# Depthwise center matmuls on TensorE split into two 64-row halves that run in alternate PSUM banks, with a new per-third semaphore

A Trainium2 kernel in raw Bass, reviewed for correctness before it was run.

## The reference

~~~python
import numpy as np
import jax
import jax.numpy as jnp
def _softmax(x, axis=-1):
    return jax.nn.softmax(x, axis=axis)
def _gelu(x):
    return jax.nn.gelu(x, approximate=True)
def _silu(x):
    return jax.nn.silu(x)
def _sigmoid(x):
    return jax.nn.sigmoid(x)
def _layernorm(x, axis=-1, eps=1e-5):
    m = jnp.mean(x, axis=axis, keepdims=True)
    v = jnp.var(x, axis=axis, keepdims=True)
    return (x - m) / jnp.sqrt(v + eps)
def _scatter_add(tgt, idx, src, axis=0):
    return tgt.at[idx].add(src)
def _segment_sum(src, seg, n):
    return jax.ops.segment_sum(src, seg, n)
kernel_name = 'mk_conv_preact_d4_conv_nchw32_7b67e4'
def setup_inputs(seed: int = 0):
    np.random.seed(seed)
    _w = jnp.asarray
    def _rec_inputs():
        import jax
        import jax.numpy as jnp
        _gk = jax.random.key(seed)
        x = -0.0001329 + 0.9999 * jax.random.normal(jax.random.fold_in(_gk, 1), (8, 32, 384, 384), jnp.float32)
        return x
    x = _rec_inputs()
    def _L0_conv_setup():
        import jax, jax.numpy as jnp
        import numpy as np
        from jax import lax
        B, C, H, W = (16, 32, 384, 384)
        NK = 32
        K = 3
        HID = 128
        key = jax.random.key(seed)
        ks = jax.random.split(key, 5)
        x = jax.random.normal(ks[0], (B, C, H, W), dtype=jnp.float32)
        w1 = jax.random.normal(ks[1], (C, HID), dtype=jnp.float32) * (1.0 / np.sqrt(C))
        b1 = jnp.zeros((HID,), dtype=jnp.float32)
        w2 = jax.random.normal(ks[2], (HID, NK * K * K), dtype=jnp.float32) * (1.0 / np.sqrt(HID))
        b2 = jnp.zeros((NK * K * K,), dtype=jnp.float32)
        return {'x': x, 'w1': w1, 'b1': b1, 'w2': w2, 'b2': b2}
    _L0_conv_all = _L0_conv_setup()
    _L0_conv_in = {k: v for k, v in _L0_conv_all.items() if k in ('w1', 'b1', 'w2', 'b2', )}
    del _L0_conv_all
    def _L1_conv_setup():
        import jax, jax.numpy as jnp
        import numpy as np
        from jax import lax
        def ste_sign(t):
            return t + lax.stop_gradient(jnp.sign(t) - t)
        key = jax.random.key(seed)
        kx, kw = jax.random.split(key)
        x = jax.random.normal(kx, (8, 32, 384, 384), dtype=jnp.float32)
        W = jax.random.normal(kw, (32, 32, 3, 3), dtype=jnp.float32)
        return {'x': x, 'W': W}
    _L1_conv_all = _L1_conv_setup()
    _L1_conv_in = {k: v for k, v in _L1_conv_all.items() if k in ('W', )}
    del _L1_conv_all
    def _L2_conv_setup():
        import jax, jax.numpy as jnp
        import numpy as np
        from jax import lax
        B, C, H, W = (16, 32, 384, 384)
        NK = 32
        K = 3
        HID = 128
        key = jax.random.key(seed)
        ks = jax.random.split(key, 5)
        x = jax.random.normal(ks[0], (B, C, H, W), dtype=jnp.float32)
        w1 = jax.random.normal(ks[1], (C, HID), dtype=jnp.float32) * (1.0 / np.sqrt(C))
        b1 = jnp.zeros((HID,), dtype=jnp.float32)
        w2 = jax.random.normal(ks[2], (HID, NK * K * K), dtype=jnp.float32) * (1.0 / np.sqrt(HID))
        b2 = jnp.zeros((NK * K * K,), dtype=jnp.float32)
        return {'x': x, 'w1': w1, 'b1': b1, 'w2': w2, 'b2': b2}
    _L2_conv_all = _L2_conv_setup()
    _L2_conv_in = {k: v for k, v in _L2_conv_all.items() if k in ('w1', 'b1', 'w2', 'b2', )}
    del _L2_conv_all
    def _L3_conv_setup():
        import jax, jax.numpy as jnp
        import numpy as np
        from jax import lax
        B, C, H, W = (16, 32, 384, 384)
        NK = 32
        K = 3
        HID = 128
        key = jax.random.key(seed)
        ks = jax.random.split(key, 5)
        x = jax.random.normal(ks[0], (B, C, H, W), dtype=jnp.float32)
        w1 = jax.random.normal(ks[1], (C, HID), dtype=jnp.float32) * (1.0 / np.sqrt(C))
        b1 = jnp.zeros((HID,), dtype=jnp.float32)
        w2 = jax.random.normal(ks[2], (HID, NK * K * K), dtype=jnp.float32) * (1.0 / np.sqrt(HID))
        b2 = jnp.zeros((NK * K * K,), dtype=jnp.float32)
        return {'x': x, 'w1': w1, 'b1': b1, 'w2': w2, 'b2': b2}
    _L3_conv_all = _L3_conv_setup()
    _L3_conv_in = {k: v for k, v in _L3_conv_all.items() if k in ('w1', 'b1', 'w2', 'b2', )}
    del _L3_conv_all
    return {
        "x": x,
        "L0_conv_w1": _L0_conv_in["w1"],
        "L0_conv_b1": _L0_conv_in["b1"],
        "L0_conv_w2": _L0_conv_in["w2"],
        "L0_conv_b2": _L0_conv_in["b2"],
        "L1_conv_W": _L1_conv_in["W"],
        "L2_conv_w1": _L2_conv_in["w1"],
        "L2_conv_b1": _L2_conv_in["b1"],
        "L2_conv_w2": _L2_conv_in["w2"],
        "L2_conv_b2": _L2_conv_in["b2"],
        "L3_conv_w1": _L3_conv_in["w1"],
        "L3_conv_b1": _L3_conv_in["b1"],
        "L3_conv_w2": _L3_conv_in["w2"],
        "L3_conv_b2": _L3_conv_in["b2"],
    }
def reference(x, L0_conv_w1, L0_conv_b1, L0_conv_w2, L0_conv_b2, L1_conv_W, L2_conv_w1, L2_conv_b1, L2_conv_w2, L2_conv_b2, L3_conv_w1, L3_conv_b1, L3_conv_w2, L3_conv_b2):
    import jax
    import jax.numpy as jnp
    def _L0_conv_ref(x, w1, b1, w2, b2):
        import jax, jax.numpy as jnp
        import numpy as np
        from jax import lax
        B, C, H, W = (16, 32, 384, 384)
        NK = 32
        K = 3
        HID = 128
        b, c, h, w = x.shape
        pooled = x.mean(axis=(2, 3))
        hdn = jax.nn.relu(pooled @ w1 + b1)
        kernels = (hdn @ w2 + b2).reshape(b, NK, K, K)
        xg = x[:, :NK].reshape(1, b * NK, h, w)
        wgt = kernels.reshape(b * NK, 1, K, K)
        pad = K // 2
        out = lax.conv_general_dilated(xg, wgt, window_strides=(1, 1), padding=[(pad, pad), (pad, pad)], feature_group_count=b * NK, dimension_numbers=('NCHW', 'OIHW', 'NCHW'))
        return out.reshape(b, NK, h, w)
    def _L1_conv_ref(x, W):
        import jax, jax.numpy as jnp
        import numpy as np
        from jax import lax
        def ste_sign(t):
            return t + lax.stop_gradient(jnp.sign(t) - t)
        xb = ste_sign(x)
        wb = ste_sign(W)
        out = lax.conv_general_dilated(xb, wb, window_strides=(1, 1), padding=[(1, 1), (1, 1)], dimension_numbers=('NCHW', 'OIHW', 'NCHW'))
        return out
    def _L2_conv_ref(x, w1, b1, w2, b2):
        import jax, jax.numpy as jnp
        import numpy as np
        from jax import lax
        B, C, H, W = (16, 32, 384, 384)
        NK = 32
        K = 3
        HID = 128
        b, c, h, w = x.shape
        pooled = x.mean(axis=(2, 3))
        hdn = jax.nn.relu(pooled @ w1 + b1)
        kernels = (hdn @ w2 + b2).reshape(b, NK, K, K)
        xg = x[:, :NK].reshape(1, b * NK, h, w)
        wgt = kernels.reshape(b * NK, 1, K, K)
        pad = K // 2
        out = lax.conv_general_dilated(xg, wgt, window_strides=(1, 1), padding=[(pad, pad), (pad, pad)], feature_group_count=b * NK, dimension_numbers=('NCHW', 'OIHW', 'NCHW'))
        return out.reshape(b, NK, h, w)
    def _L3_conv_ref(x, w1, b1, w2, b2):
        import jax, jax.numpy as jnp
        import numpy as np
        from jax import lax
        B, C, H, W = (16, 32, 384, 384)
        NK = 32
        K = 3
        HID = 128
        b, c, h, w = x.shape
        pooled = x.mean(axis=(2, 3))
        hdn = jax.nn.relu(pooled @ w1 + b1)
        kernels = (hdn @ w2 + b2).reshape(b, NK, K, K)
        xg = x[:, :NK].reshape(1, b * NK, h, w)
        wgt = kernels.reshape(b * NK, 1, K, K)
        pad = K // 2
        out = lax.conv_general_dilated(xg, wgt, window_strides=(1, 1), padding=[(pad, pad), (pad, pad)], feature_group_count=b * NK, dimension_numbers=('NCHW', 'OIHW', 'NCHW'))
        return out.reshape(b, NK, h, w)
    def _gn(v, G=16, eps=1e-5):
        B_, C_, H_, W_ = v.shape
        g = v.reshape(B_, G, C_ // G, H_, W_)
        m = jnp.mean(g, axis=(2, 3, 4), keepdims=True)
        s = jnp.var(g, axis=(2, 3, 4), keepdims=True)
        return ((g - m) / jnp.sqrt(s + eps)).reshape(v.shape)
    def _ln_c(v, eps=1e-6):
        m = jnp.mean(v, axis=1, keepdims=True)
        s = jnp.var(v, axis=1, keepdims=True)
        return (v - m) / jnp.sqrt(s + eps)
    def _ln_t(v, eps=1e-5):
        m = jnp.mean(v, axis=-1, keepdims=True)
        s = jnp.var(v, axis=-1, keepdims=True)
        return (v - m) / jnp.sqrt(s + eps)
    def _to_tokens(v):
        B_, C_, H_, W_ = v.shape
        return v.reshape(B_, C_, H_ * W_).transpose(0, 2, 1)
    def _from_tokens(t, like):
        B_, C_, H_, W_ = like.shape
        return t.transpose(0, 2, 1).reshape(B_, C_, H_, W_)
    x = x + _L0_conv_ref(_gn(x), L0_conv_w1, L0_conv_b1, L0_conv_w2, L0_conv_b2)
    x = x + _L1_conv_ref(_gn(x), L1_conv_W)
    x = x + _L2_conv_ref(_gn(x), L2_conv_w1, L2_conv_b1, L2_conv_w2, L2_conv_b2)
    x = x + _L3_conv_ref(_gn(x), L3_conv_w1, L3_conv_b1, L3_conv_w2, L3_conv_b2)
    return x
_drawn_inputs = setup_inputs
def setup_inputs(seed=0):
    import zlib
    import numpy as np
    out = dict(_drawn_inputs(seed))
    spreads = {'L0_conv_b1': (0.0, 0.1),
     'L0_conv_b2': (0.0, 0.1),
     'L2_conv_b1': (0.0, 0.736),
     'L2_conv_b2': (0.0, 0.497),
     'L3_conv_b1': (0.0, 0.712),
     'L3_conv_b2': (0.0, 0.469)}
    factors = {'L2_conv_w1': 64.0, 'L2_conv_w2': 4.727, 'L3_conv_w1': 64.0, 'L3_conv_w2': 4.706}
    for name, (base, spread) in spreads.items():
        noise = np.random.default_rng([zlib.crc32(name.encode()), seed]).standard_normal(out[name].shape)
        drawn = base * np.exp(spread * noise) if base else spread * noise
        out[name] = jnp.asarray(drawn.astype(out[name].dtype))
    for name, factor in factors.items():
        out[name] = (out[name] * factor).astype(out[name].dtype)
    return out
~~~

## The kernel before

This version passed the check below.

Parts that the change does not touch are left out, as marked.

~~~python
from contextlib import ExitStack
import numpy as np
import concourse.bass as bass
from concourse import mybir
from concourse.alu_op_type import AluOpType as ALU
ACT = mybir.ActivationFunctionType
AX = mybir.AxisListType
F32 = mybir.dt.float32
F16 = mybir.dt.float16
F8 = mybir.dt.float8e4
U8 = mybir.dt.uint8
B, C, H, W = 8, 32, 384, 384
HID = 128
TAPS = 9
S = 16
R = 8
CH = 1
P = S * CH * R
HV = C // CH
G = H // R
WS = W // S
N = G * WS
THIRDS = 3
KN = N // THIRDS
LAYERS = 4
DENSE = 1
DEPTHWISE = [0, 2, 3]
ND = len(DEPTHWISE)
GN_EPS = 1e-5
PAIRS = C // 2
BATCH_PAIRS = 2
BATCHES = PAIRS // BATCH_PAIRS
BATCH_CH = 2 * BATCH_PAIRS
HALO_SLOTS = 3
W_CHUNKS = 2
TOP, BOTTOM, LEFT, RIGHT, CORNERS, ONES_ROW = 0, 16, 32, 40, 48, 52
HALF = P // 2
SP_COPIES = 8
POOL_COPIES = 8
SUBS = 32
WINDOWS = 6
WROWS = G // WINDOWS
WN = WROWS * WS
PITCH = WS + 1
PLANE = (WROWS + 2) * PITCH
STAGED = (G + 2) * PITCH
GROUPS = 4
D_SLOTS = 3
D_HALVES = 2
D_CH = C // D_HALVES
A_HALO = 0
A_W = A_HALO + HALO_SLOTS * BATCH_PAIRS * N * 4
A_JUNK = A_W + W_CHUNKS * (BATCH_CH + BATCH_PAIRS) * P * 4
A_STAGE = A_JUNK + N * 2
A_END = A_STAGE + 2 * (BATCH_CH * STAGED + 4)
SIGN_BYTES = SUBS * PLANE + 64
A_SIGN = 0
A_DSTAGE = A_SIGN + 2 * SIGN_BYTES
A_D = A_DSTAGE + SUBS * WN * 2
A_DENSE_END = A_D + D_SLOTS * D_CH * WN * 2
ARENA = max(A_END, A_DENSE_END)
STAGE_BYTES = BATCH_CH * STAGED + 4
C_ONES = 0
C_SEL = C_ONES + P
C_OUTSIDE = C_SEL + ND * P
C_INSIDE = C_OUTSIDE + 4
C_DENSE = C_INSIDE + 4
C_KEPT = C_DENSE + 16 * TAPS
C_MASKS = C_KEPT
M_TY, M_TX = 3 * R, 3 * P
MASKS = 2 * (M_TY + M_TX) + 1
C_ALL = C_MASKS + MASKS
def places():
    p = np.arange(P)
    center = [(q % R, q // R) for q in p]
    halo = {}
    for base in (0, HALF):
        for j in range(S):
            halo[base + TOP + j] = (-1, j)
# ... lines 80 to 86 left out
def shape_constants():
# ... lines 88 to 106 left out
    for p, place in halo.items():
        taps_masks(p, place, second)
    for base in (0, HALF):
        at = base + ONES_ROW
        cst[at, second:second + R] = 1.0
# ... lines 112 to 133 left out
        return [c for c in range(C) if c % BATCH_CH < 2] if s == 0 else list(range(C - 2))
    return list(range(C - 1)) if li == 2 else []
def dve_channels(s, li):
    return [c for c in range(C) if c not in act_channels(s, li)]
def stat_count(channels, s, li):
    return sum(len(channels(t, m)) for t in range(s + 1) for m in range(ND) if (t, m) <= (s, li))
def conv_preact_kernel(nc, x, w1, b1, w2, b2, w_dense, consts, out):
    ctx = ExitStack()
    with ctx:
        def sb(name, shape, dt):
            return ctx.enter_context(nc.sbuf_tensor(name, shape, dt))
        def sem(name):
            return ctx.enter_context(nc.semaphore(name))
        y = sb("y", [P, HV, N], F32)
        arena = sb("arena", [P, ARENA // 4], F32)
        cst = sb("cst", [P, C_KEPT], F32)
        masks = sb("masks", [P, MASKS], U8)
        w1_sb = sb("w1_sb", [HID, ND, C], F32)
        w2_sb = sb("w2_sb", [HID, ND, C * TAPS], F32)
        b1_sb = sb("b1_sb", [HID, ND], F32)
        b2_sb = sb("b2_sb", [P, C * TAPS], F32)
        wd_center = sb("wd_center", [P, P], F8)
        wd_side = sb("wd_side", [P, 2, 2, 3, 32], F8)
        mean = sb("mean", [P, C], F32)
        nvar = sb("nvar", [P, C], F32)
        gmean = sb("gmean", [P, C], F32)
        dev = sb("dev", [P, C], F32)
        spread = sb("spread", [P, C], F32)
        var = sb("var", [P, C], F32)
        std = sb("std", [P, C], F32)
        rstd = sb("rstd", [P, C], F32)
        newton = sb("newton", [P, C], F32)
        pooled = sb("pooled", [P, C], F32)
        fill = sb("fill", [P, 4, PAIRS], F32)
        hid_sum = sb("hid_sum", [HID, 1], F32)
        hidden = sb("hidden", [HID, P], F32)
        taps = sb("taps", [P, C, TAPS], F32)
        halo_taps = sb("halo_taps", [P, PAIRS, TAPS], F32)
        tap_sum = sb("tap_sum", [P, PAIRS], F32)
        shift = sb("shift", [P, PAIRS], F32)
        dense_stats = sb("dense_stats", [P, C, WINDOWS, 6], F32)
        sum0 = sb("sum0", [P, C], F32)
        neg_mean = sb("neg_mean", [P, PAIRS], F32)
        acc = ctx.enter_context(nc.psum_tensor("acc", [P, 8, 512], F32))
        signs = nc.dram_tensor("signs", [P, C, STAGED], F8, kind="Internal").ap()
        dense_out = nc.dram_tensor("dense_out", [WINDOWS, P, C, WN], F16, kind="Internal").ap()
        def part(start, size, dt):
            return arena[:, start // 4:(start + size) // 4].bitcast(dt)
        halo = arena[:, A_HALO // 4:A_W // 4].rearrange("p (k q n) -> p k q n", k=HALO_SLOTS, q=BATCH_PAIRS)
        w_all = arena[:, A_W // 4:A_JUNK // 4]
        w_center = w_all[:, 0:W_CHUNKS * BATCH_CH * P].rearrange("p (k c m) -> p k c m", k=W_CHUNKS, c=BATCH_CH)
        w_halo = w_all[:, W_CHUNKS * BATCH_CH * P:].rearrange("p (k q m) -> p k q m", k=W_CHUNKS, q=BATCH_PAIRS)
        junk = part(A_JUNK, 2 * N, F8).rearrange("p (k n) -> p k n", k=2)
        stage_bytes = part(A_STAGE, 2 * STAGE_BYTES, F8)
        stage = [stage_bytes[:, k * STAGE_BYTES:k * STAGE_BYTES + BATCH_CH * STAGED]
                 .rearrange("p (c g w) -> p c g w", c=BATCH_CH, w=PITCH) for k in range(2)]
        sign_in = [part(A_SIGN + k * SIGN_BYTES, SIGN_BYTES, F8) for k in range(2)]
        d_stage = part(A_DSTAGE, SUBS * WN * 2, F16).rearrange("p (u n) -> p u n", u=SUBS)
        d_in = part(A_D, D_SLOTS * D_CH * WN * 2, F16).rearrange("p (k c n) -> p k c n", k=D_SLOTS, c=D_CH)
        raw = dense_stats[:].rearrange("p c w s -> p (c w s)")[:, 0:C * TAPS]
        raw_masks = arena[:, A_STAGE // 4:A_STAGE // 4 + MASKS]
        ones = cst[:, C_ONES:C_ONES + P]
        ps_gmean = acc[:, 6, 0:C]
        ps_half = acc[:, 6, C:2 * C]
        ps_var = acc[:, 5, 0:C]
        ps_sign = acc[:, 6, 3 * C:3 * C + PAIRS]
        ps_taps = acc[:, 7, 0:C * TAPS]
        spread_c = acc[:, 7, C * TAPS:C * TAPS + BATCH_CH * 3 * R].rearrange("p (c x i) -> p c x i", x=3, i=R)
        spread_h = acc[:, 7, C * TAPS + BATCH_CH * 3 * R:C * TAPS + (BATCH_CH + BATCH_PAIRS) * 3 * R]\
            .rearrange("p (q x i) -> p q x i", x=3, i=R)
        params_in = sem("params_in")
        dense_in = sem("dense_in")
        cleared = sem("cleared")
        masks_ready = sem("masks_ready")
        setup_done = sem("setup_done")
        loaded = [sem(f"loaded{b}") for b in range(BATCHES)]
        stored = [sem(f"stored{b}") for b in range(BATCHES)]
        act_stat = sem("act_stat")
        dve_stat = sem("dve_stat")
        means_ready = sem("means_ready")
        spread_ready = sem("spread_ready")
        group_var_ready = sem("group_var_ready")
        var_ready = sem("var_ready")
        std_ready = sem("std_ready")
        fill_ready = sem("fill_ready")
        hidden_ready = sem("hidden_ready")
        taps_ready = sem("taps_ready")
        center_ready = sem("center_ready")
        halo_w_ready = sem("halo_w_ready")
        acc_full = [sem(f"acc_full{k}") for k in range(THIRDS)]
        acc_free = [sem(f"acc_free{k}") for k in range(THIRDS)]
        halo_sides = [sem(f"halo_sides{k}") for k in range(HALO_SLOTS)]
        halo_corners = [sem(f"halo_corners{k}") for k in range(HALO_SLOTS)]
        border_done = sem("border_done")
        ring_ready = sem("ring_ready")
        stage_clean = sem("stage_clean")
        sum0_ready = sem("sum0_ready")
        neg_sum_ready = sem("neg_sum_ready")
        neg_seen = sem("neg_seen")
        sign_ready = sem("sign_ready")
        sign_out = [sem(f"sign_out{k}") for k in range(2)]
        sign_loaded = [sem(f"sign_loaded{k}") for k in range(2)]
        dense_full = sem("dense_full")
        dense_seen = sem("dense_seen")
        d_written = [sem(f"d_written{k}") for k in range(2)]
        d_loaded = [sem(f"d_loaded{k}") for k in range(D_SLOTS)]
        d_added = sem("d_added")
        d_added_last = sem("d_added_last")
        dve_link = sem("dve_link")
        act_link = sem("act_link")
        pool_link = sem("pool_link")
        LINEAR = [(TOP, S, 7, R, -WS), (BOTTOM, S, 0, R, WS), (LEFT, R, (S - 1) * R, 1, -1), (RIGHT, R, 0, 1, 1)]
        CORNER = [(CORNERS, 1, P - 1, 1, -WS - 1), (CORNERS + 1, 1, R - 1, 1, -WS + 1),
                  (CORNERS + 2, 1, (S - 1) * R, 1, WS - 1), (CORNERS + 3, 1, 0, 1, WS + 1)]
        def copy_halo(eng, kinds, bt, done):
            slot, first = bt % HALO_SLOTS, bt % BATCHES * BATCH_CH
            for row, n, source, step, move in kinds:
                size = N - abs(move)
                d0, s0 = max(-move, 0), max(move, 0)
                for odd in range(2):
                    at = odd * HALF + row
                    eng.dma_start(
                        halo[at:at + n, slot, :, d0:d0 + size],
                        y[source:source + (n - 1) * step + 1:step, first + odd:first + odd + 3:2, s0:s0 + size])\
                        .then_inc(done[slot], 16)
        def wait_halo_source(eng, bt):
            d, b = bt // BATCHES, bt % BATCHES
            s, li = d // ND, d % ND
            if bt >= HALO_SLOTS:
                eng.wait_ge(acc_full[THIRDS - 1], 2 * BATCH_PAIRS * (bt - HALO_SLOTS + 1))
            if li == 0:
                eng.wait_ge(loaded[b], 16 * (s + 1))
            elif li == 1:
                eng.wait_ge(d_added, (s + 1) * (WINDOWS * D_HALVES - 1))
                eng.wait_ge(d_added_last, s + 1)
                eng.wait_ge(ring_ready, s + 1)
            else:
                eng.wait_ge(acc_free[THIRDS - 1], (d - 1) * PAIRS + (b + 1) * BATCH_PAIRS)
        block = ctx.enter_context(nc.Block())
        @block.sync
        def _(sp):
            def load(s, b):
                at = slice(b * BATCH_CH, (b + 1) * BATCH_CH)
                sp.dma_start(y[:, at, :].rearrange("p c n -> p (c n)"),
                             x[s, :, at].rearrange("p c g w -> p (c g w)")).then_inc(loaded[b], 16)
            def store(s, b):
                at = slice(b * BATCH_CH, (b + 1) * BATCH_CH)
                sp.wait_ge(acc_free[THIRDS - 1], ((s * ND + ND - 1) * BATCHES + b + 1) * BATCH_PAIRS)
                sp.dma_start(out[s, :, at].rearrange("p c g w -> p (c g w)"),
                             y[:, at, :].rearrange("p c n -> p (c n)")).then_inc(stored[b], 16)
            def halos(bt):
                wait_halo_source(sp, bt)
                copy_halo(sp, LINEAR, bt, halo_sides)
            def write_signs(s, b):
                sp.wait_ge(sign_ready, s * PAIRS + (b + 1) * BATCH_PAIRS)
                src = stage_bytes[:, (b % 2) * STAGE_BYTES:(b % 2) * STAGE_BYTES + BATCH_CH * STAGED]
                for i in range(R):
                    to = (i % 2) * 64 + (i // 2) * S
                    sp.dma_start(signs[to:to + S, b * BATCH_CH:(b + 1) * BATCH_CH, :].rearrange("p c n -> p (c n)"),
                                 src[i:i + (S - 1) * R + 1:R, :]).then_inc(sign_out[b % 2], 16)
            def load_signs(s, w):
                done = s * WINDOWS + w
                if w >= 2:
                    sp.wait_ge(dense_full, 4 * GROUPS * (done - 1))
                for a in range(2):
                    for b in range(2):
                        q, p2 = 64 * a + 32 * b, 64 * a + b
                        sp.dma_start(
                            sign_in[w % 2][q:q + 32, 0:SUBS * PLANE].rearrange("p (u n) -> p u n", u=SUBS),
                            signs[p2:p2 + 63:2, :, w * WROWS * PITCH:w * WROWS * PITCH + PLANE]
                            .rearrange("u c n -> c u n")).then_inc(sign_loaded[w % 2], 16)
            def load_dense(s, w):
                for k in range(2):
                    sp.wait_ge(d_written[k], 64 * (s * WINDOWS + w + 1))
                for half in range(D_HALVES):
                    n = w * D_HALVES + half
                    if n >= D_SLOTS:
                        sp.wait_ge(d_added, s * (WINDOWS * D_HALVES - 1) + n - D_SLOTS + 1)
                    for i in range(R):
                        p2 = (i % 2) * 64 + (i // 2) * S
                        sp.dma_start(
                            d_in[i:i + (S - 1) * R + 1:R, n % D_SLOTS].rearrange("p c n -> p (c n)"),
                            dense_out[w, p2:p2 + S, half * D_CH:(half + 1) * D_CH, :].rearrange("p c n -> p (c n)"))\
                            .then_inc(d_loaded[n % D_SLOTS], 16)
            for b in range(BATCHES):
# ... lines 319 to 322 left out
            for s in range(B):
# ... lines 324 to 329 left out
                write_signs(s, BATCHES - 1)
                sp.wait_ge(acc_full[THIRDS - 1], 2 * (s * ND + 1) * PAIRS)
                for k in range(2):
                    sp.wait_ge(sign_out[k], 16 * R * (BATCHES // 2) * (s + 1))
# ... lines 334 to 359 left out
        def _(pool):
# ... lines 361 to 370 left out
            def border(bt):
                d, b = bt // BATCHES, bt % BATCHES
                slot, turn = bt % HALO_SLOTS, bt // HALO_SLOTS + 1
                pool.wait_ge(fill_ready, d + 1)
                pool.wait_ge(halo_sides[slot], 16 * SP_COPIES * turn)
                pool.wait_ge(halo_corners[slot], 16 * POOL_COPIES * turn)
                for kinds in ((0, 1), (2, 3)):
                    for q in range(BATCH_PAIRS):
                        of = halo[:, slot, q]
                        by_patch = of.rearrange("p (g w) -> p g w", w=WS)
                        strips = (of[:, 0:WS], of[:, N - WS:N], by_patch[:, :, 0], by_patch[:, :, WS - 1])
# ... lines 382 to 393 left out
            for s in range(B):
                for li in range(ND):
                    first = (s * ND + li) * BATCHES
                    if li == 1:
                        for n in range(WINDOWS * D_HALVES - 1):
                            w, half = n // D_HALVES, n % D_HALVES
                            uses = s * (WINDOWS * D_HALVES // D_SLOTS) + n // D_SLOTS + 1
                            pool.wait_ge(d_loaded[n % D_SLOTS], 16 * R * uses)
                            at = y[:, half * D_CH:(half + 1) * D_CH, w * WN:(w + 1) * WN]
                            nc.gpsimd.tensor_tensor(at, d_in[:, n % D_SLOTS], at, ALU.add).then_inc(d_added, 1)
                        for b in range(HALO_SLOTS):
# ... lines 405 to 420 left out
        def _(act):
# ... lines 422 to 438 left out
            def channel_stats(c):
                link(nc.scalar.activation(junk[:, 0], y[:, c, :], ACT.Identity, scale=1.0 / N,
                                          accum_out=mean[:, c:c + 1], saturate=False))
                nc.scalar.activation(junk[:, 1], y[:, c, :], ACT.Square, bias=mean[:, c:c + 1], scale=-1.0,
                                     accum_out=nvar[:, c:c + 1], saturate=False).then_inc(act_stat, 1)
            def x_stats(s):
                for c in act_channels(s, 0):
# ... lines 446 to 450 left out
            def pair_sum(s, g):
                act.wait_ge(acc_free[THIRDS - 1], s * ND * PAIRS + g + 1)
                for c in (2 * g, 2 * g + 1):
                    last = nc.scalar.activation(junk[:, c % 2], y[:, c, :], ACT.Identity, scale=1.0 / N,
                                                accum_out=sum0[:, c:c + 1], saturate=False)
                last.then_inc(sum0_ready, 1)
                if g == 0:
                    act.wait_ge(sum0_ready, s * PAIRS + 1)
            def pair_signs(s, g):
# ... lines 460 to 468 left out
                for c in range(2):
                    to = stage[b % 2][:, g % BATCH_PAIRS * 2 + c, 1:1 + G, 0:WS]
                    last = nc.scalar.activation(to, y[:, 2 * g + c, :].rearrange("p (g w) -> p g w", w=WS),
                                                ACT.Sign, bias=neg_mean[:, g:g + 1], saturate=False)
                last.then_inc(sign_ready, 1)
            def dense(s):
                for w in range(WINDOWS):
                    for bi in range(GROUPS):
                        n = (s * WINDOWS + w) * GROUPS + bi
                        half = bi // 2
                        if bi % 2 == 0:
                            act.wait_ge(d_written[half], 64 * (s * WINDOWS + w))
                        for part_ in range(2):
                            act.wait_ge(dense_full, 4 * n + 2 * (part_ + 1))
                            bank = 4 * (n % 2) + 2 * part_
                            to = d_stage[:, bi * 8 + part_ * 4:bi * 8 + part_ * 4 + 4, :]
                            nc.scalar.activation(to.rearrange("p u n -> p (u n)"), acc[:, bank:bank + 2, 0:KN],
                                                 ACT.Copy).then_inc(dense_seen, 1)
                        if bi % 2 == 1:
                            act.wait_ge(dense_seen, 2 * (n + 1))
                            for a in range(2):
                                for b in range(2):
                                    q, p2 = 64 * a + 32 * b, 64 * a + b + 32 * half
                                    act.dma_start(
                                        dense_out[w, p2:p2 + 31:2].rearrange("u c n -> c u n"),
                                        d_stage[q:q + 32, half * 16:(half + 1) * 16, :]).then_inc(d_written[half], 16)
                for k in range(2):
                    act.wait_ge(d_written[k], 64 * WINDOWS * (s + 1))
# ... lines 497 to 502 left out
            for s in range(B):
# ... lines 504 to 512 left out
                for c in act_channels(s, 2):
                    act.wait_ge(acc_free[THIRDS - 1], (d + 1) * PAIRS + c // 2 + 1)
                    channel_stats(c)
                root(d + 2)
# ... lines 517 to 519 left out
        def _(dve):
# ... lines 521 to 529 left out
            nc.vector.tensor_copy(masks[:], raw_masks).then_inc(masks_ready, 1)
            nc.vector.memset(acc[:, 7, :], 0.0)
            dve.wait_ge(dense_in, 16 * 4)
            link(nc.vector.tensor_scalar(term, raw, 0.0, None, ALU.is_lt))
            link(nc.vector.scalar_tensor_tensor(raw, raw, 0.0, term, ALU.is_gt, ALU.subtract))
            for a in range(2):
                for b in range(2):
                    for kind in range(4):
# ... lines 538 to 542 left out
                        link(nc.vector.tensor_reduce(spread[:], term3, AX.X, ALU.add))
                        link(nc.vector.tensor_copy(to, spread[:], saturate=False))
            dve.sem_inc(setup_done, 2)
            mask = {"c": (masks[:, 0:M_TY], masks[:, M_TY:M_TY + M_TX]),
# ... lines 547 to 566 left out
            def center_weights(chunk, parts=1):
                slot = chunk % W_CHUNKS
                link(by_row("c", taps[:, chunk * BATCH_CH:(chunk + 1) * BATCH_CH, :], spread_c, BATCH_CH))
                step = BATCH_CH // parts
                for c in range(0, BATCH_CH, step):
                    by_column("c", spread_c[:, c:c + step], w_center[:, slot, c:c + step], step)\
                        .then_inc(center_ready, BATCH_PAIRS // parts)
            def halo_weights(chunk):
                slot = chunk % W_CHUNKS
                link(by_row("h", halo_taps[:, chunk * BATCH_PAIRS:(chunk + 1) * BATCH_PAIRS, :], spread_h, BATCH_PAIRS))
                by_column("h", spread_h, w_halo[:, slot], BATCH_PAIRS).then_inc(halo_w_ready, BATCH_PAIRS)
            def channel_stats(c):
                parts = dense_stats[:, 0, 0:THIRDS, :]
                for k in range(THIRDS):
                    last = nc.vector.bn_stats(parts[:, k, :], y[:, c, k * KN:(k + 1) * KN])
                link(last)
                both = dense_stats[:, 0, THIRDS, 0:2]
                link(nc.vector.bn_aggr(both, parts.rearrange("p k s -> p (k s)")))
                nc.vector.tensor_copy(mean[:, c:c + 1], both[:, 0:1])
                link(nc.vector.tensor_scalar(nvar[:, c:c + 1], both[:, 1:2], float(N), None, ALU.mult))
                dve.sem_inc(dve_stat, 1)
            def head(d):
# ... lines 589 to 617 left out
                center_weights(0, BATCH_PAIRS)
                for odd in range(2):
                    at = slice(odd * HALF, (odd + 1) * HALF)
                    ins = nc.vector.tensor_tensor(
                        halo_taps[at], by_tap[at, odd:C:2, :],
                        rstd[at, odd:C:2].unsqueeze(2).to_broadcast([HALF, PAIRS, TAPS]), ALU.mult)
                link(ins)
                link(nc.vector.tensor_reduce(tap_sum[:], halo_taps[:], AX.X, ALU.add))
# ... lines 626 to 635 left out
            def evict(n, g):
                for k in range(THIRDS):
                    dve.wait_ge(acc_full[k], 2 * (n + 1))
                    at = y[:, 2 * g:2 * g + 2, k * KN:(k + 1) * KN]
                    nc.vector.tensor_tensor(at, acc[:, 2 * k:2 * k + 2, 0:KN], at, ALU.add).then_inc(acc_free[k], 1)
            def depthwise(d):
                head(d)
                for g in range(PAIRS):
                    evict(d * PAIRS + g, g)
                    chunk = g // BATCH_PAIRS + 1
                    if chunk < BATCHES:
                        if g % BATCH_PAIRS == 0:
                            center_weights(chunk)
                        else:
                            halo_weights(chunk)
            def window_stats(w, half):
                for c in range(half * D_CH, (half + 1) * D_CH):
                    last = nc.vector.bn_stats(dense_stats[:, c, w, :], y[:, c, w * WN:(w + 1) * WN])
                return last
            def dense(s):
                adds = WINDOWS * D_HALVES - 1
                for w in range(WINDOWS - 1):
                    for half in range(D_HALVES):
                        dve.wait_ge(d_added, s * adds + w * D_HALVES + half + 1)
                        window_stats(w, half)
                w, n = WINDOWS - 1, WINDOWS * D_HALVES - 1
                dve.wait_ge(d_loaded[n % D_SLOTS], 16 * R * (s + 1) * (WINDOWS * D_HALVES // D_SLOTS))
                nc.vector.memset(acc[:, 7, C * TAPS:C * TAPS + (BATCH_CH + BATCH_PAIRS) * 3 * R], 0.0)
                at = y[:, D_CH:C, w * WN:(w + 1) * WN]
                nc.vector.tensor_tensor(at, d_in[:, n % D_SLOTS], at, ALU.add).then_inc(d_added_last, 1)
                dve.wait_ge(d_added_last, s + 1)
                window_stats(w, 1)
                dve.wait_ge(d_added, (s + 1) * adds)
                link(window_stats(w, 0))
                of = dense_stats[:].rearrange("p c w (e k) -> p c (w e) k", k=3)
                means, spreads = of[:, :, :, 1], of[:, :, :, 2]
                link(nc.vector.tensor_reduce(mean[:], means, AX.X, ALU.add))
                link(nc.vector.tensor_scalar(mean[:], mean[:], 1.0 / (2 * WINDOWS), None, ALU.mult))
                link(nc.vector.tensor_tensor(means, means, mean[:].unsqueeze(2).to_broadcast([P, C, 2 * WINDOWS]),
                                             ALU.subtract))
                link(nc.vector.scalar_tensor_tensor(means, means, float(WN // 2), means, ALU.mult, ALU.mult))
                link(nc.vector.tensor_tensor(spreads, spreads, means, ALU.add))
                link(nc.vector.tensor_reduce(nvar[:], spreads, AX.X, ALU.add))
                dve.sem_inc(dve_stat, C)
            for c in dve_channels(0, 0):
                dve.wait_ge(loaded[c // BATCH_CH], 16)
                channel_stats(c)
            for s in range(B):
                for li in range(ND):
                    if li == 1:
                        dense(s)
                    depthwise(s * ND + li)
                    if li == 1:
                        for c in dve_channels(s, 2):
                            dve.wait_ge(acc_free[THIRDS - 1], (s * ND + li + 1) * PAIRS)
                            channel_stats(c)
                if s < B - 1:
                    for c in dve_channels(s + 1, 0):
                        dve.wait_ge(loaded[c // BATCH_CH], 16 * (s + 2))
                        channel_stats(c)
        @block.tensor
        def _(pe):
            pe.wait_ge(setup_done, 2)
            def both(src):
                pairs = src[:].rearrange("p (g e) -> p g e", e=2)
                return [pairs[:, :, e].unsqueeze(2).to_broadcast([P, PAIRS, 2]) for e in range(2)]
            def group_sums(to, src):
                for e, cols in enumerate(both(src)):
                    last = nc.tensor.matmul(to, ones, cols, start=e == 0, stop=e == 1)
                return last
            def head(d):
                s, li = d // ND, d % ND
                pe.wait_ge(act_stat, stat_count(act_channels, s, li))
                pe.wait_ge(dve_stat, stat_count(dve_channels, s, li))
                group_sums(ps_gmean, mean)
                nc.tensor.matmul(ps_half, ones, mean[:], start=True, stop=True).then_inc(means_ready, 1)
                pe.wait_ge(spread_ready, d + 1)
                group_sums(ps_var, spread).then_inc(group_var_ready, 1)
                nc.tensor.matmul(ps_taps, cst[:, C_SEL + li * P:C_SEL + (li + 1) * P], b2_sb[:], start=True, stop=False)
                pe.wait_ge(hidden_ready, d + 1)
                nc.tensor.matmul(ps_taps, hidden[:], w2_sb[:, li, :], start=False, stop=True).then_inc(taps_ready, 1)
            def sign_mean(s, g):
                pe.wait_ge(sum0_ready, s * PAIRS + g + 1)
                if g > 0:
                    pe.wait_ge(neg_seen, s * PAIRS + g)
                for e in range(2):
                    last = nc.tensor.matmul(ps_sign[:, g:g + 1], ones, sum0[:, 2 * g + e:2 * g + e + 1],
                                            start=e == 0, stop=e == 1)
                last.then_inc(neg_sum_ready, 1)
            def depthwise(d):
                head(d)
                for g in range(PAIRS):
                    n, chunk = d * PAIRS + g, g // BATCH_PAIRS
                    slot, q = chunk % W_CHUNKS, g % BATCH_PAIRS
                    bt = d * BATCHES + chunk
                    if d % ND == 0 and g > 1:
                        sign_mean(d // ND, g - 2)
                    pe.wait_ge(center_ready, n + 1)
                    for k in range(THIRDS):
                        if n > 0:
                            pe.wait_ge(acc_free[k], n)
                        for odd in range(2):
                            nc.tensor.matmul(acc[:, 2 * k + odd, 0:KN], w_center[:, slot, 2 * q + odd, :],
                                             y[:, 2 * g + odd, k * KN:(k + 1) * KN], start=True, stop=False)
                    pe.wait_ge(halo_w_ready, n + 1)
                    pe.wait_ge(border_done, bt + 1)
                    for k in range(THIRDS):
                        for odd in range(2):
                            at = slice(odd * HALF, (odd + 1) * HALF)
                            nc.tensor.matmul(acc[:, 2 * k + odd, 0:KN], w_halo[at, slot, q, :],
                                             halo[at, bt % HALO_SLOTS, q, k * KN:(k + 1) * KN],
                                             start=False, stop=True).then_inc(acc_full[k], 1)
                if d % ND == 0:
                    for g in (PAIRS - 2, PAIRS - 1):
                        sign_mean(d // ND, g)
            def source(w, bi, bj, count, di, dj):
                row, col = bi + di, bj + dj
                up, left = row // GROUPS, col // 8
                at = ((row % GROUPS) * 8 + col % 8) * PLANE + (1 + up) * PITCH + left
                planes = sign_in[w % 2][:, at:at + count * PLANE].rearrange("p (u n) -> p u n", u=count)
                return planes[:, :, 0:WROWS * PITCH].rearrange("p u (g w) -> p u g w", w=PITCH)[:, :, :, 0:WS]
            def dense(s):
                for k in range(THIRDS):
                    pe.wait_ge(acc_free[k], (s * ND + 1) * PAIRS)
                pe.wait_ge(neg_seen, (s + 1) * PAIRS)
                for w in range(WINDOWS):
                    pe.wait_ge(sign_loaded[w % 2], 64 * (s * (WINDOWS // 2) + w // 2 + 1))
                    for bi in range(GROUPS):
                        n = (s * WINDOWS + w) * GROUPS + bi
                        if n >= 2:
                            pe.wait_ge(dense_seen, 2 * (n - 1))
                        first = 4 * (n % 2)
                        for t in range(4):
                            for kind in range(3):
                                for a in range(2):
                                    for b in range(2):
                                        di = (1 if a else -1) if kind != 1 else 0
                                        dj = (1 if b else -1) if kind != 0 else 0
                                        at = slice(64 * a + 32 * b, 64 * a + 32 * b + 32)
                                        split = t == 0 and dj < 0 or t == 3 and dj > 0
                                        for u in range(2) if split else (0,):
                                            count = 1 if split else 2
                                            nc.tensor.matmul(
                                                acc[at, first + t, u * WN:(u + count) * WN], wd_side[:, a, b, kind, :],
                                                source(w, bi, 2 * t + u, count, di, dj), start=kind == 0, stop=False)
                        for t in range(4):
                            nc.tensor.matmul(acc[:, first + t, 0:KN], wd_center[:], source(w, bi, 2 * t, 2, 0, 0),
                                             start=False, stop=True).then_inc(dense_full, 1)
            for s in range(B):
                for li in range(ND):
                    if li == 1:
                        dense(s)
                    depthwise(s * ND + li)
def kernel(**inputs):
    import concourse.bacc as bacc
    from concourse.bass_utils import run_bass_kernel_spmd
    def lay(a):
        return np.ascontiguousarray(a)
    xs = np.asarray(inputs["x"]).reshape(B, HV, CH, G, R, WS, S).transpose(0, 6, 2, 4, 1, 3, 5)
    arrays = {"x": lay(xs).reshape(B, P, HV, G, WS)}
    for n, name in enumerate(("L0", "L2", "L3")):
        for part in ("w1", "b1", "w2", "b2"):
            arrays[f"{part}_{n}"] = lay(inputs[f"{name}_conv_{part}"])
    arrays["w_dense"] = lay(np.asarray(inputs["L1_conv_W"]).reshape(C, C, TAPS).transpose(1, 0, 2)).reshape(C, C * TAPS)
    arrays["consts"] = shape_constants()
    nc = bacc.Bacc("TRN2", target_bir_lowering=False, num_devices=1)
    aps = {name: nc.dram_tensor(name, a.shape, mybir.dt.from_np(a.dtype), kind="ExternalInput").ap()
           for name, a in arrays.items()}
    out = nc.dram_tensor("out", (B, P, HV, G, WS), F32, kind="ExternalOutput").ap()
    conv_preact_kernel(nc, aps["x"], *([aps[f"{part}_{n}"] for n in range(3)] for part in ("w1", "b1", "w2", "b2")),
                       aps["w_dense"], aps["consts"], out)
    r = run_bass_kernel_spmd(nc, [arrays], core_ids=[0])
    got = r.results[0]["out"].reshape(B, S, CH, R, HV, G, WS).transpose(0, 4, 2, 5, 3, 6, 1)
    return lay(got).reshape(B, C, H, W)
~~~

## The change

The center product of each depthwise channel pair contracted all 128 partitions in one matmul per bank. It is now two 64-row matmuls, placed so that the lower half works on one channel's bank while the upper half works on the other's, and the two row tiles of the array can run together. A second turn swaps the banks and accumulates the missing halves. The semaphores `half_added[k]` keep two row tiles from writing one bank at the same time, both between the turns and before the halo matmuls.

~~~diff
--- before.py
+++ after.py
@@ -220,8 +220,9 @@
         taps_ready = sem("taps_ready")
         center_ready = sem("center_ready")
         halo_w_ready = sem("halo_w_ready")
         acc_full = [sem(f"acc_full{k}") for k in range(THIRDS)]
+        half_added = [sem(f"half_added{k}") for k in range(THIRDS)]
         acc_free = [sem(f"acc_free{k}") for k in range(THIRDS)]
         halo_sides = [sem(f"halo_sides{k}") for k in range(HALO_SLOTS)]
         halo_corners = [sem(f"halo_corners{k}") for k in range(HALO_SLOTS)]
         border_done = sem("border_done")
@@ -730,17 +731,24 @@
                     bt = d * BATCHES + chunk
                     if d % ND == 0 and g > 1:
                         sign_mean(d // ND, g - 2)
                     pe.wait_ge(center_ready, n + 1)
-                    for k in range(THIRDS):
-                        if n > 0:
-                            pe.wait_ge(acc_free[k], n)
-                        for odd in range(2):
-                            nc.tensor.matmul(acc[:, 2 * k + odd, 0:KN], w_center[:, slot, 2 * q + odd, :],
-                                             y[:, 2 * g + odd, k * KN:(k + 1) * KN], start=True, stop=False)
+                    for turn in range(2):
+                        for k in range(THIRDS):
+                            if turn == 1:
+                                pe.wait_ge(half_added[k], 4 * n + 2)
+                            elif n > 0:
+                                pe.wait_ge(acc_free[k], n)
+                            for half in range(2):
+                                odd = half ^ turn
+                                at = slice(half * HALF, (half + 1) * HALF)
+                                nc.tensor.matmul(acc[:, 2 * k + odd, 0:KN], w_center[at, slot, 2 * q + odd, :],
+                                                 y[at, 2 * g + odd, k * KN:(k + 1) * KN],
+                                                 start=turn == 0, stop=False).then_inc(half_added[k], 1)
                     pe.wait_ge(halo_w_ready, n + 1)
                     pe.wait_ge(border_done, bt + 1)
                     for k in range(THIRDS):
+                        pe.wait_ge(half_added[k], 4 * n + 4)
                         for odd in range(2):
                             at = slice(odd * HALF, (odd + 1) * HALF)
                             nc.tensor.matmul(acc[:, 2 * k + odd, 0:KN], w_halo[at, slot, q, :],
                                              halo[at, bt % HALO_SLOTS, q, k * KN:(k + 1) * KN],
~~~

## The check

The check is the build for the chip, then a run in the instruction-level simulator with its race detector on. The run must end, and the outputs must be finite and agree with the reference within bounds. The ways it can end:

A. it passes
B. a data race: two accesses to the same memory (SBUF, PSUM or DRAM) that nothing orders, a PSUM bank conflict among them
C. a semaphore race: a wait that different increments can meet, or an increment or clear that is not ordered with a wait and can change what the wait sees
D. deadlock or hang: instructions wait on each other for ever, whether the build finds the cycle, the simulator stops, or the run times out
E. NaN or inf turns up in an output or on the way
F. wrong values: finite, but they differ from the reference by more than the check allows
G. a read of memory that was never written or still holds another tile's data, or an access out of bounds
H. the build refuses the kernel: no space, an operand or instruction that the hardware rules do not allow, or a check of the builder such as low-precision accumulation
I. the chip stops the program with an error

## The review, before the run

**Two row tiles in one PSUM bank (highest risk).** The Trainium skill's PSUM page says two TensorE writes from different row tiles into one bank and quadrant collide, and that software must keep them apart. With `odd = half ^ turn`, the writers are as follows.
- Bank 2k: rows 0–63 in turn 0, rows 64–127 in turn 1, then the halo with rows 0–63.
- Bank 2k+1: rows 64–127, then rows 0–63, then the halo with rows 64–127.

Every change of row tile in a bank has a wait in front of it. These are `pe.wait_ge(half_added[k], 4 * n + 2)` before turn 1 and `pe.wait_ge(half_added[k], 4 * n + 4)` before the halo. Inside one turn the six matmuls go to six different banks, so what may overlap is disjoint.

**Counts of `half_added[k]`.** Each pair adds two in turn 0 and two in turn 1.
- At n = 0 the waits are 2 and 4. At n = 383 they are 1534 and 1536, and the total is 4·384 = 1536.
- Level 4n+2 needs both turn-0 increments. No turn-1 increment can supply one, because turn 1 for that k is issued behind the wait.
- The next pair's increments come behind the 4n+4 wait. No wait can be met by the wrong increment.
- PE waits only for matmuls it has already issued, so no cycle arises.

**Reuse of the banks.** Turn 0 keeps `elif n > 0: pe.wait_ge(acc_free[k], n)`. DVE's `evict` increments `acc_free[k]` once per pair after reading both banks. Turn 1 needs no such wait, since turn 0 already owns the bank. At n = 0 the skipped wait matches the old code.

**Accumulation flags.** `start=turn == 0` gives each bank exactly one start per pair, on its first writer. All outputs have M = 128 and columns 0:KN, so the start covers all four quadrants. Turn 1 and the halo accumulate, and the last halo matmul carries `stop=True`. The sum over rows 0–63 plus 64–127 is the old contraction.

**Reads of `y` against eviction.** `evict` overwrites third k after `acc_full[k] >= 2 * (n + 1)`. The halo matmuls that raise it follow the 4n+4 wait, so all four center reads of that third are finished. Swapping the turns does not expose `y`.

**Reads of `w_center` and the arena.**
- `center_weights(chunk)` rewrites a slot only after evictions that cover its previous use.
- `load_signs` reuses the arena after `acc_full[THIRDS - 1]`. The k = 2 halo matmuls come after the 4n+4 waits of all three thirds, so no half matmul is still reading.
- `center_ready` is awaited at n+1 before either turn. Both halves and both channels of the pair are covered, as before.

**Other users of the banks.** `sign_mean` writes bank 6, and spreads and taps use bank 7. `ps_var` in bank 5 is consumed by DVE before `center_ready` rises. Dense work waits on `acc_free` for every k. The following depthwise head waits for `dve_stat`, which depends on ACT having emptied the dense banks and on the DMA round trip.

**Shapes and build rules.** `w_center[at, slot, 2 * q + odd, :]` is [64, 128]. `y[at, 2 * g + odd, ...]` is [64, 384]. Both start at partition 0 or 64, and the existing halo matmuls use the same operand shape in fp32. KN = 384 fits one bank. About 71 semaphores are declared with the three new ones, against the 256 on the core, of which some are reserved.

**Numerics.** Only the fp32 summation order changes. The L1 sign can flip for values within rounding of the group mean, but the old order had the same exposure against the reference. No new NaN source or unwritten operand appears.

**Least trusted place.** The handover from turn 1 to the halo deserves the least trust, because three row-tile changes in one bank depend on a same-engine semaphore. The numbers close it for each k. The sign sensitivity comes second.

Chances: A 0.91, B 0.03, C 0.01, D 0.01, E 0.005, F 0.015, G 0.005, H 0.01, I 0.005.

Forecast: A

## The result

The version passed the check. It also gave the right result on a Trainium2 chip.

## An earlier try

An earlier version of this change failed with a data race:

~~~text
PsumBankConflict: PSUM bank conflict (core 0): PE WRITE(acc) and the earlier PE WRITE(acc) both use PSUM bank 1, partitions 0-31, and nothing orders them: the earlier instruction is PE instruction #9 and engine PE is only synchronized with PE instructions through #7. PSUM collision: two Tensor Engine matmuls from different row tiles (stationary operands at SBUF partitions 64 and 0, tiling mode 64x128) write the same PSUM bank quadrant (partitions 0-127 and 0-127) without ordering. The PE array runs different row tiles of one tiling mode concurrently; on trn2 this is NRT error 1004 (PSUM_COLLISION) at 4 or more fp32 columns per matmul and silently wrong sums at 1-2 columns. Order the two with a semaphore wait, or put them on different banks. (neuron-cc's scheduler fences such pairs, in a pass concourse does not run; Tile serializes the accesses to each PSUM bank.)
Prior Instruction I-23103 :  PE Matmult out=[dt.float32@acc_set+512:[[4096, 128], [1, 384]]] in=[dt.float32@y_set+2360448:[[36864, 64], [1, 384]], dt.float32@arena_set+756608:[[11712, 64], [1, 128]]] start_tensor_calc=True stop_tensor_calc=False tile_size=(64, 128) tile_position=(64, 0) 
[cut]
~~~

From that version to this one:

~~~diff
--- before.py
+++ after.py
@@ -215,18 +215,19 @@
         group_var_ready = sem("group_var_ready")
         var_ready = sem("var_ready")
         std_ready = sem("std_ready")
         fill_ready = sem("fill_ready")
         hidden_ready = sem("hidden_ready")
         taps_ready = sem("taps_ready")
         center_ready = sem("center_ready")
         halo_w_ready = sem("halo_w_ready")
         acc_full = [sem(f"acc_full{k}") for k in range(THIRDS)]
+        half_added = [sem(f"half_added{k}") for k in range(THIRDS)]
         acc_free = [sem(f"acc_free{k}") for k in range(THIRDS)]
         halo_sides = [sem(f"halo_sides{k}") for k in range(HALO_SLOTS)]
         halo_corners = [sem(f"halo_corners{k}") for k in range(HALO_SLOTS)]
         border_done = sem("border_done")
         ring_ready = sem("ring_ready")
         stage_clean = sem("stage_clean")
         sum0_ready = sem("sum0_ready")
         neg_sum_ready = sem("neg_sum_ready")
         neg_seen = sem("neg_seen")
@@ -727,29 +728,32 @@
                 for g in range(PAIRS):
                     n, chunk = d * PAIRS + g, g // BATCH_PAIRS
                     slot, q = chunk % W_CHUNKS, g % BATCH_PAIRS
                     bt = d * BATCHES + chunk
                     if d % ND == 0 and g > 1:
                         sign_mean(d // ND, g - 2)
                     pe.wait_ge(center_ready, n + 1)
                     for turn in range(2):
                         for k in range(THIRDS):
-                            if turn == 0 and n > 0:
+                            if turn == 1:
+                                pe.wait_ge(half_added[k], 4 * n + 2)
+                            elif n > 0:
                                 pe.wait_ge(acc_free[k], n)
                             for half in range(2):
                                 odd = half ^ turn
                                 at = slice(half * HALF, (half + 1) * HALF)
                                 nc.tensor.matmul(acc[:, 2 * k + odd, 0:KN], w_center[at, slot, 2 * q + odd, :],
                                                  y[at, 2 * g + odd, k * KN:(k + 1) * KN],
-                                                 start=turn == 0, stop=False)
+                                                 start=turn == 0, stop=False).then_inc(half_added[k], 1)
                     pe.wait_ge(halo_w_ready, n + 1)
                     pe.wait_ge(border_done, bt + 1)
                     for k in range(THIRDS):
+                        pe.wait_ge(half_added[k], 4 * n + 4)
                         for odd in range(2):
                             at = slice(odd * HALF, (odd + 1) * HALF)
                             nc.tensor.matmul(acc[:, 2 * k + odd, 0:KN], w_halo[at, slot, q, :],
                                              halo[at, bt % HALO_SLOTS, q, k * KN:(k + 1) * KN],
                                              start=False, stop=True).then_inc(acc_full[k], 1)
                 if d % ND == 0:
                     for g in (PAIRS - 2, PAIRS - 1):
                         sign_mean(d // ND, g)
             def source(w, bi, bj, count, di, dj):
~~~

## Which parts matter

Each of these was run through the same check:

- the change without its part at lines 734 to 739 (from `for k in range(THIRDS):`) of the kernel before: deadlocked ("DeadlockException: Deadlock detected! / simulate(): machine quiescent with 41 timeline(s) still parked — deadlock: /   core 0 I-13506: parked on SemWait { wait: SyncWait { sync_type: semaphore, id: 133, ant_name: Some("acc_full0"), wait_mode: sem_ge_imm, wait_value: Some(2), wait_reg: None }, receive_overhead_ns: 7 }")
- the change without its part at lines 743 to 743 (from `for odd in range(2):`) of the kernel before: failed with a data race ("PsumBankConflict: PSUM bank conflict (core 0): PE WRITE(acc) and the earlier PE WRITE(acc) both use PSUM bank 0, partitions 0-31, and nothing orders them: the earlier instruction is PE instruction #15 and engine PE is only synchronized with PE instructions through #13. PSUM collision: two Tensor Engine matmuls from different row tiles (stationary operands at SBUF partitions 64 and 0, tiling mode 64x128) write the same PSUM bank quadrant (partitions 0-127 and 0-127) without ordering. The PE array runs different row tiles of one tiling mode concurrently; o")

## Why

The change makes different row tiles of the array write the same PSUM bank. It holds because PE waits on a semaphore at each change of row tile in a bank.

**Turn 0 to turn 1.** With `odd = half ^ turn`, bank 2k takes rows 0–63 and then rows 64–127; bank 2k+1 takes them the other way round. `pe.wait_ge(half_added[k], 4 * n + 2)` makes turn 1 wait until both turn-0 matmuls of that third have completed.

The earlier try had the same bank swap but no such wait, and it decides this point. Its message names "PE instruction #9" in bank 1 and says PE "is only synchronized with PE instructions through #7". In code order `head` issues seven matmuls: two for `ps_gmean`, one for `ps_half`, two for `ps_var`, two for `ps_taps`. With numbering from 1, #8 and #9 are turn 0 of k = 0, and #9 has `half` = 1 and writes bank 1. That fits the printed `tile_position=(64, 0)` and `start_tensor_calc=True`. The next matmul to bank 1 is turn 1, `half` = 0, so its stationary operand starts at partition 0, as the message says.

**Turn 1 to the halo.** The halo matmul returns bank 2k to rows 0–63 and bank 2k+1 to rows 64–127. `pe.wait_ge(half_added[k], 4 * n + 4)` stands in front of both. The run without this line failed in bank 0 at "PE instruction #15", with PE synchronized through #13. By the same count turn 0 is #8–#13, and #15 is turn 1, k = 0, `half` = 1, which writes bank 0 from rows 64–127. Synchronization through #13 is what the turn-1 waits give, so they work but reach no further.

**Halo to the next pair.** The halo ends each bank on the row tile that the next pair's turn 0 starts with. `pe.wait_ge(acc_free[k], n)` also waits for `evict` to have read both banks.

**The counts.** Each pair adds four to each `half_added[k]`. Turn-1 matmuls are issued behind the 4n+2 wait and the next pair's behind the 4n+4 wait, so no later increment can fill in for a missing one. A level of 4n+1 would leave one turn-0 matmul unordered (not run).

**Increments and waits belong together.** In the run without the new center loop, nothing increments `half_added`, but the halo wait stays. In code order PE stands at that wait, before the halo matmul that increments `acc_full[k]`. DVE stands later in the chain, in `evict`, at `dve.wait_ge(acc_full[k], 2 * (n + 1))`. DVE waits for PE, and PE waits for an increment that no instruction makes. The printed wait on `acc_full0` with value 2 fits `evict` at n = 0, k = 0.

**Accumulation.** `start=turn == 0` marks only the first writer of each bank. Turn 1 and the halo add to it, so the 128-row sum is complete. A start in turn 1 as well would discard the first half of the sum (not run).

**Not settled.** No run left out only the 4n+2 wait; the earlier try lacked both waits. The error against the reference is not printed, so the numerical margin is unknown. Nothing shows whether the two row tiles gain time.

## On a chip

A simulator pass leaves open whether the row tiles really stay apart in the array's own timing; the result above says the version also gave the right result on a Trainium2 chip. The Trainium skill's page "PSUM — Partial Sum Buffer" reports that such a collision raises error 1004 at four or more fp32 columns, and `KN` is 384, so a missing wait that lets two such matmuls overlap would be expected to show as an error there; one that happens not to overlap them would not. Whether the split is faster on the chip rests on nothing shown.

## The review in hindsight

The forecast was right. The deciding step was the list of row tiles per bank over one pair: "Bank 2k: rows 0–63 in turn 0, rows 64–127 in turn 1, then the halo with rows 0–63." It then found a wait in front of each change and showed with 4n+2 and 4n+4 that no later increment could satisfy either.

Its least trusted place, the handover from turn 1 to the halo, is where the run with that wait left out failed.

One slip of wording stands in that paragraph: "three row-tile changes in one bank". By the review's own list there are three uses and two changes per pair, because the next pair's turn 0 starts on the halo's row tile. The conclusion does not depend on it.

The claim that `ps_var` in bank 5 is consumed before `center_ready` rises rested partly on lines left out above. The earlier try's message shows PE already synchronized through #7, the last matmul of `head`, but says nothing of DVE's read; for that read there is the pass with the race detector on.

## What to carry to other kernels

When a contraction is split into row tiles, list for each PSUM bank the partition start of every matmul that writes it, in code order. At each change of row tile within one tiling mode, look for a wait on the earlier matmul's completion or an explicit drain; program order on the Tensor Engine did not count as either in the runs above. Include matmuls that the split leaves alone, such as the halo products here, since they can be the next row tile in the bank. Check that every new wait keeps its increments, because a wait without them ended in a deadlock.
